# A change to a kernel

A Trainium2 kernel in raw Bass. Each change is traced through the code before it is run; then its result is given, and at the end why.

## The inputs

The reference program's inputs, by name, type and shape:

~~~text
x: float32 [3125, 64]
src: int32 [100000]
dst: int32 [100000]
edge_attr_64: float32 [100000, 64]
edge_type_8: int32 [100000]
edge_weight: float32 [100000]
L0_gnn_W0: float32 [64, 64]
L0_gnn_b0: float32 [64]
L0_gnn_a0: float32 [1, 128]
L0_gnn_ab0: float32 [1]
L0_gnn_W1: float32 [64, 64]
L0_gnn_b1: float32 [64]
L0_gnn_a1: float32 [1, 128]
L0_gnn_ab1: float32 [1]
L0_gnn_W2: float32 [64, 64]
L0_gnn_b2: float32 [64]
L0_gnn_a2: float32 [1, 128]
L0_gnn_ab2: float32 [1]
L1_gnn_u: float32 [16, 64]
L1_gnn_W1a: float32 [128, 128]
L1_gnn_b1a: float32 [128]
L1_gnn_W1b: float32 [128, 64]
L1_gnn_b1b: float32 [64]
L1_gnn_W2a: float32 [192, 128]
L1_gnn_b2a: float32 [128]
L1_gnn_W2b: float32 [128, 64]
L1_gnn_b2b: float32 [64]
L2_gnn_weight: float32 [8, 64, 64]
L2_gnn_self_loop_w: float32 [64, 64]
L3_gnn_W1p: float32 [128, 64]
L3_gnn_b1p: float32 [128]
L3_gnn_W1n: float32 [128, 64]
L3_gnn_b1n: float32 [128]
L3_gnn_W2p: float32 [64, 128]
L3_gnn_b2p: float32 [64]
L3_gnn_W2n: float32 [64, 128]
L3_gnn_b2n: float32 [64]
~~~

## The kernel

This version passes the check below. Parts that the changes do not touch are left out, as marked.

~~~python
import concourse.bass as bass
from concourse import mybir
from contextlib import ExitStack, contextmanager
FP32 = mybir.dt.float32
FP16 = mybir.dt.float16
BF16 = mybir.dt.bfloat16
UINT8 = mybir.dt.uint8
INT32 = mybir.dt.int32
INT16 = mybir.dt.int16
ALU = mybir.AluOpType
ACT = mybir.ActivationFunctionType
AX = mybir.AxisListType
P = 128
N = 3125
E = 100000
D = 64
H = 128
RELS = 8
TN = 125
NT = N // TN
NPAD = NT * P
ET = 784
EPAD = ET * P
NB = 5
# ... lines 25 to 29 left out
SLOTS = 3
SPAN = 81
BINS = -(-N // SPAN)
NTRIPLE = BINS // SLOTS
# ... lines 34 to 40 stand in the diff
RING = 3
MARK_LOADS = 5
EARLY_MARKS = 2
FILL = 5
# ... lines 45 to 77 left out
    at = {}
# ... lines 79 to 95 left out
def semaphores(nc, tag):
    held = []
    def sem(name):
        held.append(nc.alloc_semaphore(f"{tag}_{name}"))
        return held[-1]
# ... lines 101 to 103 left out
class Chain:
    def __init__(self, eng, sem):
        self.eng, self.sem, self.n = eng, sem, 0
    def link(self, ins):
        self.n += 1
        ins.then_inc(self.sem, 1)
        self.eng.wait_ge(self.sem, self.n)
def bin_rows(b):
    row = lambda n: n // TN * P + n % TN
    first, last = row(b * SPAN), row(min(b * SPAN + SPAN, N) - 1)
# ... lines 114 to 117 left out
def bin_parts(b):
    first, end = bin_rows(b)
    edge = min(end, (first // P + 1) * P)
    return [(m, stop - start, start // P, start % P) for m, start, stop in
            ((0, first, edge), (edge - first, edge, end)) if stop > start]
# ... lines 123 to 125 left out
class Program:
    def __init__(self, nc, ctx, dram):
        self.nc, self.ctx, self.dram = nc, ctx, dram
        sb = self.sb
        self.x = sb("x", [P, NT, D])
        self.h = sb("h", [P, NT, D])
        self.acc = sb("acc", [P, NT, FIELD])
        self.ident = sb("ident", [P, P])
        self.ident16 = sb("ident16", [P, P], FP16)
        self.lane = sb("lane", [P, RELS])
        self.minus_lane = sb("minus_lane", [P, 1])
        self.bin_lane = sb("bin_lane", [P, BIN_ROWS])
        self.bin_first = sb("bin_first", [P, BINS])
        self.all_rows = sb("all_rows", [P, NT, P], INT16)
# ... lines 140 to 146 stand in the diff
        self.per_node = sb("per_node", [P, 4, NT])
        self.var = sb("var", [P, NT, 2])
        self.std = sb("std", [P, NT, 2])
        self.ones = sb("ones", [P, P])
        self.z = sb("z", [P, NT, ZROW])
        self.table = sb("table", [P, NT, H])
# ... lines 153 to 156 left out
        self.big = sb("big", [P, NT, H])
# ... lines 158 to 161 left out
        self.psum = ctx.enter_context(nc.psum_tensor("psum", [P, 8, 512], FP32))
        dram_rows = lambda name, rows, cols: nc.dram_tensor(name, (rows, cols), FP32, kind="Internal").ap()
        self.slots = dram_rows("slots", NSLOT, REC)
# ... lines 165 to 171 left out
        sb = self.sb
# ... lines 173 to 177 left out
    def sb(self, name, shape, dtype=FP32):
        return self.ctx.enter_context(self.nc.sbuf_tensor(name, shape, dtype))
# ... lines 180 to 186 left out
def setup(k):
    nc, d = k.nc, k.dram
    with ExitStack() as ctx, semaphores(nc, "su") as sem:
        sb = lambda name, shape, dt=FP32: ctx.enter_context(nc.sbuf_tensor(name, shape, dt))
# ... lines 191 to 195 left out
        with nc.Block() as block:
            @block.sync
            def _(sp):
                sp.dma_start(k.x[:, :, :], d["x"].rearrange("(t p) f -> p t f", p=P)).then_inc(loaded, 16)
                for name, source in weight_sources(d).items():
                    sp.dma_start(k.weight[name][:, :], source).then_inc(weights, 16)
# ... lines 202 to 217 left out
            def _(dve):
                v = nc.vector
                v.memset(k.big[:, :, :], 0.0).then_inc(cleared, 1)
# ... lines 221 to 233 left out
def edge_slots(k, meta):
    nc, d = k.nc, k.dram
    with ExitStack() as ctx, semaphores(nc, "es") as sem:
        sb = lambda name, shape, dt=FP32: ctx.enter_context(nc.sbuf_tensor("es_" + name, shape, dt))
# ... lines 238 to 247 left out
        below, link, diag = sb("below", [P, P]), sb("link", [P, P]), sb("diag", [P, P])
        row, prev = sb("row", [1, 2 * P]), sb("prev", [P, 1])
        total, before = sb("total", [P, 1]), sb("before", [P, 2])
        lane_f, tiles_f = sb("lane_f", [P, 1]), sb("tiles_f", [P, 1])
# ... lines 252 to 254 left out
        with nc.Block() as block:
# ... lines 256 to 262 left out
            def _(act):
# ... lines 264 to 266 left out
                for c in range(0, NCHUNK, FILL):
                    to = k.slots[c * SLOTS * P:(c + FILL) * SLOTS * P, :]
                    act.dma_start(to.rearrange("(p s) f -> p (s f)", p=P), flat[:, 0:per]).then_inc(k.filled, 16)
# ... lines 270 to 278 left out
            def _(dve):
# ... lines 280 to 297 left out
                dve.sem_inc(row_in, 1)
# ... lines 299 to 303 left out
                dve.sem_inc(row_in, 1)
# ... lines 305 to 325 left out
                dve.sem_inc(row_in, 1)
# ... lines 327 to 329 left out
                for i in range(NT + 1):
                    if i < NT:
                        if i >= 2:
                            dve.wait_ge(chosen, i - 1)
                        v.tensor_scalar(mask[:, i % 2, :], key[:, :], i + 1.0, None, ALU.is_equal).then_inc(masked, 1)
# ... lines 335 to 348 left out
                dve.sem_inc(row_in, 1)
                triple = pair
                magic_round(v, chain, triple[:, :], d_bin[:, :], 1.0 / SLOTS, -0.33)
                chain.link(v.scalar_tensor_tensor(dst[:, :], triple[:, :], -float(SLOTS), d_bin[:, :], ALU.mult, ALU.add))
                chain.link(v.scalar_tensor_tensor(rank[:, :], rank[:, :], float(SLOTS), dst[:, :], ALU.mult, ALU.add))
                chain.link(v.scalar_tensor_tensor(pair[:, :], triple[:, :], float(NT), s_tile[:, :], ALU.mult, ALU.add))
                chain.link(v.tensor_scalar(pair[:, :], pair[:, :], float(SLOTS * P), -float(SLOTS), ALU.mult, ALU.add))
# ... lines 356 to 360 left out
                chain.link(v.tensor_scalar(before[:, 0:1], before[:, 0:1], LEFT - 1.0, None, ALU.add))
                chain.link(v.scalar_tensor_tensor(last_key[:, :], last_key[:, :], before[:, 0:1], scratch[:, :],
                                                  ALU.add, ALU.mult))
# ... lines 364 to 370 stand in the diff
            @block.tensor
            def _(pe):
# ... lines 373 to 422 left out
        at = slice(y * MARK_LOADS, (y + 1) * MARK_LOADS)
# ... lines 424 to 427 left out
        sb = lambda name, shape, dt=FP32: ctx.enter_context(nc.sbuf_tensor("ek_" + name, shape, dt))
# ... lines 429 to 507 left out
def build_counts(k, att, meta):
    nc = k.nc
    PS_SETS = 3
    with ExitStack() as ctx:
        sb = lambda name, shape, dt=FP32: ctx.enter_context(nc.sbuf_tensor("bc_" + name, shape, dt))
# ... lines 513 to 516 left out
        sem = ctx.enter_context(semaphores(nc, "bc"))
        first_ready, first_used = sem("first_ready"), sem("first_used")
        more_ready, more_used = sem("more_ready"), sem("more_used")
        summed, evacuated, above_ready, fence = sem("summed"), sem("evacuated"), sem("above_ready"), sem("fence")
# ... lines 521 to 536 left out
        zero_out = sem("zero_out")
# ... lines 538 to 566 left out
        with nc.Block() as block:
            @block.vector
            def _(dve):
# ... lines 570 to 580 left out
                dve.sem_inc(more_used, 1)
                done, blocks = block_count(dve)
                for at in range(NWIN):
# ... lines 584 to 588 left out
                    with dve.Fori(0, steps) as i:
                        dve.wait_ge(more_used, before + i)
                        dve.sem_inc(fence, 1)
# ... lines 592 to 594 left out
            def _(pe):
# ... lines 596 to 601 left out
                def edge_products(g, j, mark_sum):
                    job, bank = side_job(g, j)
# ... lines 604 to 606 left out
                    for t in range(BATCH):
                        last = nc.tensor.matmul(k.psum[:, bank, t * P:(t + 1) * P], attr[j][:, t * P:(t + 1) * P],
                                                k.weight["W1a_edge"][:, :], start=t == 0, stop=True,
                                                skip_group_check=True)
# ... lines 611 to 625 left out
                for at in range(NWIN):
# ... lines 627 to 629 left out
                    if at >= PS_SETS:
                        pe.wait_ge(evacuated, at + 1 - PS_SETS)
# ... lines 632 to 634 left out
                    with pe.Fori(0, steps) as i:
                        pe.wait_ge(more_ready, before + i)
                        pe.sem_inc(fence, 1)
                        products(y, more_s, more_t, False, more_used)
                    nc.regs_add(done, done, steps)
                    if not sides(g, w):
                        pe.wait_ge(more_used, before + steps)
                        pe.sem_inc(summed, 1)
# ... lines 643 to 650 left out
            def _(act):
                def take_window(g, w):
# ... lines 653 to 656 left out
                    nc.scalar.activation(count_cols(g)[:, :, w * WIN:(w + 1) * WIN],
                                         ps[(g * GROUP_WIN + w) % PS_SETS].rearrange("p (t c) -> p t c", c=WIN),
                                         ACT.Copy)\
                        .then_inc(evacuated, 1)
                def take_rec(g, j):
                    job, bank = side_job(g, j)
# ... lines 663 to 672 left out
                def take_marks(g, i, job, bank):
# ... lines 674 to 677 left out
                    nc.scalar.activation(marks[:, a * P:b * P], k.psum[0:GROUP, bank, 0:(b - a) * P], ACT.Copy)\
                        .then_inc(side_taken, 1)
                def find_above(g):
                    act.wait_ge(evacuated, (g + 1) * GROUP_WIN)
# ... lines 682 to 691 left out
                    find_above(g)
                for i in range(NMARK):
                    take_marks(NGROUP - 1, i, *last_marks(i))
# ... lines 695 to 702 stand in the diff
                        if first < ET:
                            pool.wait_ge(direct_made, g * DIRECT + j + 1)
                            for t in range(BATCH):
# ... lines 706 to 712 stand in the diff
            def _(sp):
                by_source = att.counts.rearrange("(t p) c -> p t c", p=P)
                def load_attr(g, j):
# ... lines 716 to 727 left out
                def store_counts(g):
                    sp.wait_ge(evacuated, (g + 1) * GROUP_WIN)
# ... lines 730 to 750 left out
def attention_layer(k, layer, att):
    nc = k.nc
    tag, last_layer = f"a{layer}", layer == 2
    PER_BANK = 7
    with ExitStack() as ctx, semaphores(nc, tag) as sem:
        sb = lambda name, shape, dt=FP32: ctx.enter_context(nc.sbuf_tensor(f"{tag}_{name}", shape, dt))
# ... lines 757 to 774 left out
        RESULT = D + 1 if last_layer else D + 3
# ... lines 776 to 781 left out
        with nc.Block() as block:
# ... lines 783 to 815 left out
            def _(dve):
                v, chain = nc.vector, Chain(dve, step)
                for sm in (raised, masked, used):
                    dve.sem_inc(sm, NQ)
                v.memset(shifts[:, :], 0.0)
                if not last_layer:
# ... lines 822 to 831 left out
                    dve.sem_inc(w_ready, 1)
# ... lines 833 to 852 left out
                v.scalar_tensor_tensor(shifts[0:GROUP, NGROUP:2 * NGROUP], d_group[:, :], SLOPE, e_max[:, :],
                                       ALU.mult, ALU.subtract).then_inc(shift_step, 1)
                dve.wait_ge(shift_step, 2)
                v.tensor_copy(shifts_t[:, :], k.psum[0:2 * NGROUP, 7, 0:P]).then_inc(shift_step, 1)
# ... lines 857 to 915 left out
            def _(pe):
                pe.wait_ge(shift_step, 1)
                nc.tensor.transpose(k.psum[0:2 * NGROUP, 7, 0:P], shifts[:, :], k.ident[:, :]).then_inc(shift_step, 1)
                def add_up(s, c):
                    pe.wait_ge(masked, s * NQ + c + 1 + NQ)
                    for a in range(CUTS[c], CUTS[c + 1], BANK):
                        b = min(a + BANK, N)
                        last = nc.tensor.matmul(sums[:, a:b], k.z[:, s, 0:D + 1], probs[:, a:b], start=s == 0, stop=True,
                                                skip_group_check=True)
# ... lines 925 to 933 left out
                for t in range(NT):
                    at = (t % PER_BANK) * RESULT
                    to, tile = k.psum[0:TN, t // PER_BANK, at:at + RESULT], sums_t[:, t * TN:(t + 1) * TN]
# ... lines 937 to 951 left out
def edge_pass(k, tag, kind, pieces, table, width, cols):
# ... lines 953 to 955 left out
    ROW_SLOTS, DST_SLOTS, MSG_SLOTS, SUM_SLOTS = 8, 4, 4, 3
    edges, relations = kind == "edges", kind == "relations"
    HOT_SLOTS = 2 if relations else 8
    KEY_BANKS = 2 if edges or relations else 0
    LOOKUPS = [c for c in range(NCHUNK) if by_lookup(c) or not relations]
# ... lines 961 to 965 left out
    slots = lambda a, c: a[:, c * SLOTS:(c + 1) * SLOTS]
    with ExitStack() as ctx, semaphores(nc, tag) as sem:
        sb = lambda name, shape, dt=FP32: ctx.enter_context(nc.sbuf_tensor(f"{tag}_{name}", shape, dt))
        described, spelled, hot_made, looked_up = sem("described"), sem("spelled"), sem("hot_made"), sem("looked_up")
        key_taken, rows_taken, msg_made, dst_made = sem("key_taken"), sem("rows_taken"), sem("msg_made"), sem("dst_made")
        added, evacuated, step = sem("added"), sem("evacuated"), sem("step")
        rec_in = [sem(f"rec_in{y}") for y in range(LOADS)]
        rows_in = [sem(f"rows_in{y}") for y in range(ROW_SLOTS)]
        left_in, left_idx, left_rows = sem("left_in"), sem("left_idx"), sem("left_rows")
        left_hot, left_msg, left_sum, left_step = sem("left_hot"), sem("left_msg"), sem("left_sum"), sem("left_step")
        left_free, fence, weighed, squared = sem("left_free"), sem("fence"), sem("weighed"), sem("squared")
        hot_io = [sem(f"hot_io{y}") for y in range(HOT_SLOTS)]
        found = FIELD if edges else width
        hot_dst = sb("hot_dst", [P, DST_SLOTS, SLOTS, BIN_ROWS])
        if edges:
            rec = sb("rec", [P, LOADS, FILL * SLOTS, REC])
            sums = sb("sums", [P, SUM_SLOTS, SLOTS, FIELD])
            square = sb("square", [P, 2, SLOTS * P])
        if relations:
            rows = sb("rows", [P, ROW_SLOTS, SLOTS, width])
            key_rows = sb("key_rows", [P, 2, SLOTS * P], FP16)
            hot_src = sb("hot_src", [P, 2, RELS, SLOTS * P], BF16)
# ... lines 988 to 991 left out
            msg = sb("msg", [P, MSG_SLOTS, SLOTS, cols])
        if kind == "near":
# ... lines 994 to 1007 stand in the diff
            if relations:
                return k.psum[:, 2 + 2 * (n % 2):4 + 2 * (n % 2), :]
            return k.psum[:, KEY_BANKS + n % ROW_BANKS, 0:SLOTS * found].rearrange("p (s c) -> p s c", c=found)
        def sum_bank(j):
            return k.psum[0:BIN_ROWS, 6 + j % 2, 0:SLOTS * wide].rearrange("p (w c) -> p w c", c=wide)
        with nc.Block() as block:
            @block.sync
            def _(sp):
                def place(j):
                    sp.wait_ge(evacuated, j + 1)
                    for b in bins_of(j):
# ... lines 1019 to 1024 stand in the diff
                            n = LOOKUP_NO[c]
# ... lines 1026 to 1031 stand in the diff
                            sp.wait_ge(rows_taken, (b - LOADS + 1) * FILL)
                        done = b * FILL - (LOADS + 1) * FILL
                        if done >= NT and done % NT == 0:
                            place(done // NT - 1)
                            placed_to = done // NT
                        first = b * FILL * SLOTS * P
                        source = k.slots[first:first + FILL * SLOTS * P, :]
                        sp.dma_start(rec[:, b % LOADS, :, :].rearrange("p (c s) f -> p c (s f)", s=SLOTS),
                                     source.rearrange("(c p s) f -> p c (s f)", p=P, s=SLOTS)).then_inc(rec_in[b % LOADS], 16)
# ... lines 1041 to 1046 left out
                elif not relations:
                    for n in range(len(LOOKUPS)):
                        if n >= HOT_SLOTS:
                            sp.wait_ge(looked_up, n - HOT_SLOTS + 1)
                        done = n - HOT_SLOTS - LOOK_AHEAD - 3
                        if done >= NT and done % NT == 0:
# ... lines 1053 to 1067 stand in the diff
                    for s in range(SLOTS):
                        at = c * SLOTS + s
                        pool.indirect_dma_start(rows[:, n % ROW_SLOTS, s, 0:width], None, table,
                                                bass.IndirectOffsetOnAxis(k.slot_rel[:, at:at + 1], 0))\
# ... lines 1072 to 1081 stand in the diff
                def describe(b):
                    got = rec[:, b % LOADS, :, :]
                    at = slice(b * FILL * SLOTS, (b + 1) * FILL * SLOTS)
# ... lines 1085 to 1089 left out
                    v.tensor_tensor(by_chunk(k.slot_dst[:, at]), by_chunk(got[:, :, H + 4]), from_bin, ALU.subtract)
                    v.tensor_copy(k.slot_w[:, at, :], got[:, :, H + 1:H + 3])
                    v.scalar_tensor_tensor(k.slot_rel[:, at], got[:, :, H + 3], float(RELS), got[:, :, H + 5],
                                           ALU.mult, ALU.add)
                    chain.link(v.tensor_tensor(k.slot_lo[:, at], got[:, :, H + 3], first, ALU.subtract))
                    v.scalar_tensor_tensor(k.slot_key[:, at], got[:, :, H + 5], float(P), k.slot_lo[:, at],
# ... lines 1096 to 1105 left out
                def hot_target(c):
                    if c >= DST_SLOTS:
                        dve.wait_ge(added, c - DST_SLOTS + 1)
                    to = hot_dst16 if relations and looks_up(c) else hot_dst
# ... lines 1110 to 1113 left out
                def weigh(c):
# ... lines 1115 to 1117 left out
                    v.tensor_tensor(factor[:, c % MSG_SLOTS, :, :], got[:, :, D:D + 2], slots(k.slot_w, c), ALU.mult)\
                        .then_inc(weighed, 1)
# ... lines 1120 to 1122 left out
                def message(c):
                    got = looked(c)
                    if edges:
# ... lines 1126 to 1128 left out
                        v.tensor_tensor(sums[:, c % SUM_SLOTS, :, :], got, rec[:, c // FILL % LOADS, part:part + SLOTS, 0:FIELD],
# ... lines 1130 to 1133 left out
                    to = msg[:, c % MSG_SLOTS, :, :].rearrange("p s (a f) -> p s a f", a=2)
                    if kind == "near":
                        by = factor[:, c % MSG_SLOTS, :, :]
                        dve.wait_ge(weighed, c + 1)
                        x = got[:, :, 0:D].unsqueeze(2).broadcast_to([P, SLOTS, 2, D])
                    else:
# ... lines 1140 to 1148 stand in the diff
                            hot_source(c)
                if kind == "near":
                    weigh(0)
                for c in range(NCHUNK):
                    if edges and c % FILL == 0 and c // FILL + READ_AHEAD < NCHUNK // FILL:
                        describe(c // FILL + READ_AHEAD)
                    if relations and c + 3 < NCHUNK and looks_up(c + 3):
                        hot_source(c + 3)
                    hot_target(c)
                    if kind == "near" and c + 1 < NCHUNK:
# ... lines 1159 to 1218 stand in the diff
                    n = LOOKUP_NO[c]
                    act.wait_ge(spelled, n + 1)
                    if n >= 2:
# ... lines 1222 to 1238 left out
                def square_key(c):
# ... lines 1240 to 1243 left out
                    nc.scalar.activation(square[:, n % 2, :], key_bank(n), ACT.Square, bias=k.minus_lane[:, 0:1])\
                        .then_inc(squared, 1)
                def hot_source(c):
                    n = LOOKUP_NO[c]
                    act.wait_ge(squared, n + 1)
# ... lines 1249 to 1253 left out
                def evacuate(j):
                    act.wait_ge(added, (j + 1) * NT)
                    if j >= 2:
                        act.wait_ge(placed[j % 2], parts_placed(j % 2, j))
                    nc.scalar.activation(totals[:, j % 2, :, :], sum_bank(j), ACT.Copy).then_inc(evacuated, 1)
                nc.scalar.preload_act_table(ACT.Copy)
                for c in range(-SPELL_AHEAD, NCHUNK):
                    ahead = c + SPELL_AHEAD - 1
                    if edges and c >= 0:
                        rectify(c)
                    if edges and 0 <= ahead < NCHUNK and looks_up(ahead):
                        square_key(ahead)
                    if edges and 0 <= ahead - 1 < NCHUNK and looks_up(ahead - 1):
                        hot_source(ahead - 1)
                    if relations and 0 <= c + 4 < NCHUNK and looks_up(c + 4):
                        take_key(c + 4)
                    if relations and 0 <= c + 1 < NCHUNK and looks_up(c + 1):
                        take_rows(c + 1)
# ... lines 1272 to 1277 stand in the diff
                    n = LOOKUP_NO[c]
                    if edges:
                        pe.wait_ge(described, c // FILL + 1)
                    if n >= KEY_BANKS:
                        pe.wait_ge(key_taken if relations else squared, n - KEY_BANKS + 1)
                    key = k.slot_key if relations else k.slot_lo
                    for s in range(SLOTS):
                        at = c * SLOTS + s
                        last = nc.tensor.matmul(key_bank(n)[:, s * P:(s + 1) * P], key[:, at:at + 1].broadcast_to([P, P]),
                                                k.ident16[:, :], start=s == 0, stop=True, skip_group_check=True)
                    last.then_inc(spelled, 1)
                def look_up(c):
                    n, row = LOOKUP_NO[c], piece_row(c, not relations)
                    if edges or relations:
# ... lines 1292 to 1295 left out
                    if relations:
                        if n >= 2:
                            pe.wait_ge(msg_made, n - 1)
                        for s in range(SLOTS):
                            to = got[:, s // 2, s % 2 * 3 * D:(s % 2 + 1) * 3 * D]
# ... lines 1301 to 1303 left out
                    else:
                        if n >= ROW_BANKS:
                            pe.wait_ge(rows_taken, LOOKUPS[n - ROW_BANKS] + 1)
                        for s in range(SLOTS):
                            for piece in range(3):
                                last = nc.tensor.matmul(got[:, s, :], hot_src[:, n % HOT_SLOTS, s * P:(s + 1) * P],
                                                        pieces[:, row, piece, :], start=s == 0 and piece == 0, stop=True,
                                                        skip_group_check=True)
                    last.then_inc(looked_up, 1)
                def add_up(c):
# ... lines 1314 to 1316 left out
                    if not relations:
                        pe.wait_ge(msg_made if edges else rows_taken, c + 1)
# ... lines 1319 to 1322 left out
                    if i == 0 and j >= 2:
                        pe.wait_ge(evacuated, j - 1)
                    for s in range(SLOTS):
                        to, first, y = sum_bank(j)[:, s, :], i == 0 and s == 0, c % DST_SLOTS
                        if relations and looks_up(c):
                            got = msg[:, LOOKUP_NO[c] % MSG_SLOTS, s, :]
                            nc.tensor.matmul(to, hot_dst16[:, y, s, :], got[:, 0:2 * D], start=first, stop=True,
                                             skip_group_check=True)
                            last = nc.tensor.matmul(to[:, 0:D], hot_dst16[:, y, s, :], got[:, 2 * D:3 * D], start=False,
                                                    stop=True, skip_group_check=True)
                        else:
                            got = rows[:, n % ROW_SLOTS, s, :] if relations else msg[:, c % MSG_SLOTS, s, :]
                            last = nc.tensor.matmul(to[:, 0:D] if relations else to, hot_dst[:, y, s, :], got, start=first, stop=True,
                                                    skip_group_check=True)
                    last.then_inc(added, 1)
                for c in range(-SPELL_AHEAD, NCHUNK):
                    if KEY_BANKS and c + SPELL_AHEAD < NCHUNK and looks_up(c + SPELL_AHEAD):
                        spell(c + SPELL_AHEAD)
                    if 0 <= c + LOOK_AHEAD < NCHUNK and looks_up(c + LOOK_AHEAD):
# ... lines 1342 to 1362 stand in the diff
        self.k, self.tag = k, tag
        self.before = self.load = self.store = self.after = None
# ... lines 1365 to 1372 left out
    def build(self):
        k, nc, tag = self.k, self.k.nc, self.tag
        with ExitStack() as ctx, semaphores(nc, tag) as sem:
            step, staged, turned, copied = sem("step"), sem("staged"), sem("turned"), sem("copied")
            mid_sum, mid_ready, out_sum, taken = sem("mid_sum"), sem("mid_ready"), sem("out_sum"), sem("taken")
# ... lines 1378 to 1384 left out
            width = P if self.cols <= P else 512
# ... lines 1386 to 1390 left out
            ins, turned_in = [k.node_in], [k.node_inT]
            if self.load:
                ins.append(ctx.enter_context(nc.sbuf_tensor(f"{tag}_in", [P, NB, H], FP32)))
                turned_in.append(ctx.enter_context(nc.sbuf_tensor(f"{tag}_inT", [P, NB * P], FP32)))
            with nc.Block() as block:
                @block.vector
                def _(dve):
# ... lines 1398 to 1400 left out
                    if self.load:
                        def load_step(i):
                            if i >= 2:
                                dve.wait_ge(turned, i - 1)
                            self.load(i, ins[i % 2]).then_inc(staged, 1)
                        load_step(0)
                        for i in range(NSTEP):
# ... lines 1408 to 1411 left out
                            dve.wait_ge(taken if self.take else out_sum, i + 1)
# ... lines 1413 to 1419 left out
                def _(pe):
# ... lines 1421 to 1439 left out
                    def multiply(i):
# ... lines 1441 to 1444 left out
                        if i >= OUT_BANKS:
                            pe.wait_ge(taken if self.take else stored, i + 1 - OUT_BANKS)
                        rows = self.w_out.shape[0]
                        source = turned_in[i % 2] if self.w_mid is None else k.node_midT
# ... lines 1449 to 1472 left out
                def _(act):
# ... lines 1474 to 1483 left out
                    if self.load:
                        for i in range(NSTEP):
# ... lines 1486 to 1490 left out
                            if self.take and i:
                                act.wait_ge(out_sum, i)
                                self.take(act, i - 1, out_bank(i - 1)).then_inc(taken, 1)
                        if self.take:
                            act.wait_ge(out_sum, NSTEP)
                            self.take(act, NSTEP - 1, out_bank(NSTEP - 1)).then_inc(taken, 1)
# ... lines 1497 to 1505 left out
                def _(sp):
                    if self.loads:
                        self.loads(sp)
                    if self.step_table:
                        to, source = self.step_table
                        for i in range(NSTEP):
                            sp.wait_ge(taken, i + 1)
                            sp.dma_start(to[:, i * NB:(i + 1) * NB, :], source(i)).then_inc(self.sent[i % 2], 16)
                        for y in range(2):
                            sp.wait_ge(self.sent[y], 16 * len(range(y, NSTEP, 2)))
                    if self.tables:
                        sp.wait_ge(table_ready, 1)
                        for to, source in self.tables:
                            sp.dma_start(to, source).then_inc(written, 16)
                        sp.wait_ge(written, 16 * len(self.tables))
def root(phase, dve):
    dve.sem_inc(phase.root_in, 1)
# ... lines 1523 to 1535 left out
def divide_by_sum(k, chain, out):
    v = k.nc.vector
    rest = k.per_node[:, 0, :]
# ... lines 1539 to 1541 left out
def attention_nodes(k, layer, att):
# ... lines 1543 to 1557 left out
        phase.before = before
    def after(dve, chain):
# ... lines 1560 to 1569 left out
        v.tensor_reduce(k.per_node[0:1, 0, 1:2], k.psum[0:1, 7, 0:P], AX.X, ALU.min).then_inc(phase.fold_in, 1)
# ... lines 1571 to 1575 left out
        dve.sem_inc(phase.fold_in, 1)
# ... lines 1577 to 1579 left out
        first = min(RING, MOVED_NODES[layer])
# ... lines 1581 to 1593 left out
    phase.after = after
# ... lines 1595 to 1615 left out
    phase.before, phase.after = before, after
# ... lines 1617 to 1621 left out
def edge_mean(k):
# ... lines 1623 to 1626 left out
    def before(dve, chain):
# ... lines 1628 to 1632 left out
        dve.sem_inc(phase.root_in, 1)
# ... lines 1634 to 1642 left out
    phase.before, phase.store = before, store
# ... lines 1644 to 1658 left out
    phase.before, phase.after = before, after
# ... lines 1660 to 1663 left out
def relation_table(k, pieces):
    phase, v = NodePhase(k, "rt"), k.nc.vector
    rows = RELS * D * NB // H
    wide = [a[:, 0:rows, :].rearrange("p t c -> p (t c)").rearrange("p (t c) -> p t c", c=RELS * D) for a in (k.big, k.table)]
# ... lines 1668 to 1677 left out
    def store(i, ps):
        value, rest = by_relation(wide[i % 2][:, 0:NB:2, :]), by_relation(k.rel_rest[:, :, :])
        v.tensor_tensor(rest, value, part(i, 0), ALU.subtract).then_inc(phase.inner, 1)
        v.wait_ge(phase.inner, i * 2 + 1)
        v.tensor_copy(part(i, 1), rest).then_inc(phase.inner, 1)
# ... lines 1683 to 1704 left out
    phase.after = after
# ... lines 1706 to 1727 left out
    phase.before, phase.after = before, after
# ... lines 1729 to 1743 left out
    phase.after = after
# ... lines 1745 to 1762 left out
def program(nc, dram, out):
    with ExitStack() as ctx:
# ... lines 1765 to 1772 left out
        with nc.sbuf_tensor("marks_now", [GROUP, NGROUP, NPAD], UINT8) as att.marks_now, semaphores(nc, "am") as sem:
# ... lines 1774 to 1780 left out
        with nc.sbuf_tensor("edge_pieces", [P, NT, 3, FIELD], BF16) as pieces:
# ... lines 1782 to 1785 left out
        with nc.sbuf_tensor("rel_pieces", [P, looked_up, RELS, 3 * D], BF16) as pieces:
            with nc.sbuf_tensor("rel_rest", [P, LOOKED_UP, RELS * D], FP32) as k.rel_rest:
                relation_table(k, pieces)
            edge_pass(k, "rp", "relations", pieces, k.rel_rows, D, D)
        with nc.sbuf_tensor("near_pieces", [P, NT, 3, D + 2], BF16) as pieces:
            with nc.sbuf_tensor("near", [P, NT, D + 2], FP32) as k.near:
                near_table(k, pieces)
            edge_pass(k, "sp", "near", pieces, k.near_rows, D + 2, H)
        with nc.sbuf_tensor("far_pieces", [P, NT, 3, H], BF16) as pieces:
# ... lines 1795 to 1808 left out
    got = {}
# ... lines 1810 to 1842 left out
~~~

## The check

Each version is built for the chip and then run in the instruction-level simulator with its race detector on. The run must end, and the outputs must be finite and agree with the reference within bounds. A version can fail by a data race, a semaphore race, a deadlock, NaN or inf, wrong values, a read of memory that it has not written, or a refusal by the build. The simulator fills memory that was never written with NaN and refuses most reads of bytes that still belong to an earlier tile.

## Change 1, to the kernel above

~~~diff
--- before.py
+++ after.py
@@ -34,7 +34,7 @@
 NCHUNK = NTRIPLE * NT
 NTILE = NCHUNK * SLOTS
 LEFT = NTILE * P
-NSLOT = LEFT + EPAD + P
+NSLOT = LEFT + EPAD + 2 * P
 FIELD = H + 3
 REC = H + 6
 META = REC - H
@@ -140,7 +140,7 @@
         self.tile_first = sb("tile_first", [P, NT, SLOTS])
         self.left_tiles = sb("left_tiles", [1, 1], INT32)
         self.idx = sb("idx", [P, ET_LOADED], INT32)
-        self.zero_idx = sb("zero_idx", [P, 1], INT32)
+        self.zero_idx = sb("zero_idx", [P, 2], INT32)
         self.zero_rec = sb("zero_rec", [P, REC])
         self.dinv = sb("dinv", [P, NT, 2])
         self.d_low = sb("d_low", [P, NT])
@@ -364,7 +364,8 @@
                 chain.link(v.tensor_tensor(pair[:, :], pair[:, :], last_key[:, :], ALU.add))
                 v.tensor_copy(k.idx[:, 0:ET], pair[:, :])
                 chain.link(v.tensor_scalar(lane_f[:, :], k.lane[:, 0:1], float(LEFT), before[:, 1:2], ALU.add, ALU.add))
-                v.tensor_copy(k.zero_idx[:, :], lane_f[:, :])
+                v.tensor_copy(k.zero_idx[:, 0:1], lane_f[:, :])
+                v.tensor_scalar(k.zero_idx[:, 1:2], lane_f[:, :], float(P), None, ALU.add)
                 magic_round(v, chain, tiles_f[:, :], before[:, 1:2], 1.0 / P, 0.498)
                 chain.link(v.tensor_scalar(tiles_f[:, :], tiles_f[:, :], 1.0, None, ALU.max))
                 chain.link(v.tensor_copy(k.left_tiles[:, :], tiles_f[0:1, :]))
@@ -695,8 +696,9 @@
             @block.gpsimd
             def _(pool):
                 pool.wait_ge(k.filled, 16 * (NCHUNK // FILL))
-                pool.indirect_dma_start(k.slots, bass.IndirectOffsetOnAxis(k.zero_idx[:, 0:1], 0),
-                                        k.zero_rec[:, :], None).then_inc(zero_out, 16)
+                for y in range(2):
+                    pool.indirect_dma_start(k.slots, bass.IndirectOffsetOnAxis(k.zero_idx[:, y:y + 1], 0),
+                                            k.zero_rec[:, :], None).then_inc(zero_out, 16)
                 for g in range(NGROUP):
                     for j in range(DIRECT):
                         first = (g * PRE_JOBS + j) * BATCH
@@ -706,7 +708,7 @@
                                 pool.indirect_dma_start(k.slots,
                                                         bass.IndirectOffsetOnAxis(k.idx[:, first + t:first + t + 1], 0),
                                                         rec[:, j, t, :], None).then_inc(scattered[j], 16)
-                pool.wait_ge(zero_out, 16)
+                pool.wait_ge(zero_out, 2 * 16)
                 for j in range(DIRECT):
                     pool.wait_ge(scattered[j], 16 * BATCH * len(range(j, ET // BATCH, PRE_JOBS)))
             @block.sync
@@ -994,14 +996,22 @@
             factor = sb("factor", [P, MSG_SLOTS, SLOTS, 2])
         left_rec, left_f = sb("left_rec", [P, REC]), sb("left_f", [P, 1])
         left_no = sb("left_no", [P, 1], INT32)
-        left_row, left_out = sb("left_row", [P, width]), sb("left_out", [P, FIELD])
-        left_dst = k.big
+        left_row, left_out, left_rest = sb("left_row", [P, width]), sb("left_out", [P, FIELD]), sb("left_rest", [P, FIELD])
+        left_parts = sb("left_parts", [P, 3, FIELD], BF16)
+        left_dst = k.big[:, :, :].rearrange("p t c -> p (t c)").bitcast(BF16)[:, 0:NPAD].rearrange("p (t c) -> p t c", c=P)
+        left_cols = {"edges": FIELD, "relations": D}.get(kind, H)
+        LEFT_BANKS = (NT + 3) // 4
+        LEFT_STEPS = {"edges": 5, "relations": 4, "near": 5, "far": 4}[kind]
         wide = 2 * D if relations else cols
         totals = sb("totals", [BIN_ROWS, 2, SLOTS, wide])
         placed = [sem("placed0"), sem("placed1")]
         bins_of = lambda j: range(j * SLOTS, (j + 1) * SLOTS)
         def parts_placed(y, triples):
             return 16 * sum(len(bin_parts(b)) for j in range(y, triples, 2) for b in bins_of(j))
+        def last_parts():
+            j = NTRIPLE - 1
+            return [(k.acc[at:at + rows_now, tile, 0:wide], totals[m:m + rows_now, j % 2, b % SLOTS, :])
+                    for b in bins_of(j) for m, rows_now, tile, at in bin_parts(b)]
         def key_bank(n):
             return k.psum[:, n % KEY_BANKS, 0:SLOTS * P]
         def row_bank(n):
@@ -1019,6 +1029,10 @@
                         for m, rows_now, tile, at in bin_parts(b):
                             sp.dma_start(k.acc[at:at + rows_now, tile, 0:wide],
                                          totals[m:m + rows_now, j % 2, b % SLOTS, :]).then_inc(placed[j % 2], 16)
+                def place_last():
+                    sp.wait_ge(evacuated, NTRIPLE)
+                    for to, source in last_parts()[0::2]:
+                        sp.dma_start(to, source).then_inc(placed[(NTRIPLE - 1) % 2], 16)
                 def store_hot(b):
                     for c in range(b * FILL, (b + 1) * FILL):
                         if looks_up(c):
@@ -1026,6 +1040,7 @@
                             sp.wait_ge(hot_made, n + 1)
                             sp.dma_start(k.hot_rows[n, :, :], hot_src[:, n % HOT_SLOTS, :]).then_inc(hot_io[n % HOT_SLOTS], 16)
                 placed_to = 0
+                sp.dma_start(left_rec[:, :], k.slots[LEFT:LEFT + P, :]).then_inc(left_in, 16)
                 if edges:
                     for b in range(NCHUNK // FILL):
                         if b >= LOADS:
@@ -1053,15 +1068,19 @@
                             place(done // NT - 1)
                             placed_to = done // NT
                         sp.dma_start(hot_src[:, n % HOT_SLOTS, :], k.hot_rows[n, :, :]).then_inc(hot_io[n % HOT_SLOTS], 16)
-                for j in range(placed_to, NTRIPLE):
+                for j in range(placed_to, NTRIPLE - 1):
                     place(j)
+                place_last()
                 left_count = sp.value_load(k.left_tiles[0:1, 0:1], min_val=1, max_val=EPAD // P)
                 with sp.Fori(0, left_count) as i:
-                    sp.wait_ge(left_free, i + 1)
+                    sp.wait_ge(left_sum, i * LEFT_BANKS + LEFT_BANKS)
                     sp.sem_inc(fence, 1)
-                    sp.dma_start(left_rec[:, :], k.slots[bass.ds(i * P + LEFT, P), :]).then_inc(left_in, 16)
+                    sp.dma_start(left_rec[:, :], k.slots[bass.ds(i * P + LEFT + P, P), :]).then_inc(left_in, 16)
             @block.gpsimd
             def _(pool):
+                pool.wait_ge(left_idx, 1)
+                pool.indirect_dma_start(left_row[:, :], None, table,
+                                        bass.IndirectOffsetOnAxis(left_no[:, 0:1], 0)).then_inc(left_rows, 16)
                 for n, c in enumerate(FETCHES):
                     if n >= ROW_SLOTS:
                         pool.wait_ge(added, FETCHES[n - ROW_SLOTS] + 1)
@@ -1072,10 +1091,12 @@
                             .then_inc(rows_in[n % ROW_SLOTS], 16)
                 left_count = pool.value_load(k.left_tiles[0:1, 0:1], min_val=1, max_val=EPAD // P)
                 with pool.Fori(0, left_count) as i:
-                    pool.wait_ge(left_idx, i + 1)
+                    pool.wait_ge(left_idx, i + 2)
                     pool.sem_inc(fence, 1)
                     pool.indirect_dma_start(left_row[:, :], None, table,
                                             bass.IndirectOffsetOnAxis(left_no[:, 0:1], 0)).then_inc(left_rows, 16)
+                    pool.wait_ge(left_rows, i * 16 + 32)
+                    pool.sem_inc(fence, 1)
             @block.vector
             def _(dve):
                 v, chain = nc.vector, Chain(dve, step)
@@ -1140,9 +1161,49 @@
                         by, x = slots(k.slot_w, c), got.rearrange("p s (a f) -> p s a f", a=2)
                     v.tensor_tensor(to, x, by.unsqueeze(3).broadcast_to([P, SLOTS, 2, D]), ALU.mult)\
                         .then_inc(rows_taken, 1)
+                def left_number():
+                    if relations:
+                        v.scalar_tensor_tensor(left_no[:, :], left_rec[:, H + 3:H + 4], float(RELS),
+                                               left_rec[:, H + 5:H + 6], ALU.mult, ALU.add).then_inc(left_idx, 1)
+                    else:
+                        v.tensor_copy(left_no[:, :], left_rec[:, H + 3:H + 4]).then_inc(left_idx, 1)
+                def left_message(i):
+                    taken = 0
+                    def link(ins):
+                        nonlocal taken
+                        taken += 1
+                        ins.then_inc(left_step, 1)
+                        dve.wait_ge(left_step, i * LEFT_STEPS + taken)
+                        dve.sem_inc(fence, 1)
+                    out = left_out[:, 0:left_cols]
+                    v.tensor_scalar(left_dst, k.all_rows[:, :, :], left_rec[:, H + 4:H + 5], None, ALU.is_equal)\
+                        .then_inc(left_hot, 1)
+                    dve.wait_ge(left_rows, i * 16 + 16)
+                    dve.sem_inc(fence, 1)
+                    if edges:
+                        v.tensor_copy(left_out[:, H:FIELD], left_rec[:, H:FIELD])
+                        link(v.tensor_tensor(left_out[:, 0:H], left_row[:, :], left_rec[:, 0:H], ALU.add))
+                        link(v.tensor_scalar(left_out[:, 0:H], left_out[:, 0:H], 0.0, None, ALU.max))
+                    elif relations:
+                        link(v.tensor_copy(out, left_row[:, :]))
+                    elif kind == "near":
+                        link(v.tensor_tensor(left_out[:, H:H + 2], left_row[:, D:D + 2], left_rec[:, H + 1:H + 3], ALU.mult))
+                        v.tensor_scalar(left_out[:, 0:D], left_row[:, 0:D], left_out[:, H:H + 1], None, ALU.mult)
+                        link(v.tensor_scalar(left_out[:, D:2 * D], left_row[:, 0:D], left_out[:, H + 1:H + 2], None, ALU.mult))
+                    else:
+                        v.tensor_scalar(left_out[:, 0:D], left_row[:, 0:D], left_rec[:, H + 1:H + 2], None, ALU.mult)
+                        link(v.tensor_scalar(left_out[:, D:2 * D], left_row[:, D:2 * D], left_rec[:, H + 2:H + 3], None, ALU.mult))
+                    rest = left_rest[:, 0:left_cols]
+                    link(v.tensor_copy(left_parts[:, 0, 0:left_cols], out))
+                    link(v.tensor_tensor(rest, out, left_parts[:, 0, 0:left_cols], ALU.subtract))
+                    link(v.tensor_copy(left_parts[:, 1, 0:left_cols], rest))
+                    v.tensor_tensor(left_parts[:, 2, 0:left_cols], rest, left_parts[:, 1, 0:left_cols], ALU.subtract)\
+                        .then_inc(left_msg, 1)
                 if edges:
                     for b in range(READ_AHEAD):
                         describe(b)
+                dve.wait_ge(left_in, 16)
+                left_number()
                 if relations:
                     for c in range(3):
                         if looks_up(c):
@@ -1159,60 +1220,31 @@
                         weigh(c + 1)
                     if not relations:
                         message(c)
+                left_count = dve.value_load(k.left_tiles[0:1, 0:1], min_val=1, max_val=EPAD // P)
+                with dve.Fori(0, left_count) as i:
+                    left_message(i)
+                    for y in range(2):
+                        dve.wait_ge(placed[y], parts_placed(y, NTRIPLE))
+                    dve.sem_inc(fence, 1)
+                    for b in range(LEFT_BANKS):
+                        if b == LEFT_BANKS - 1:
+                            dve.wait_ge(left_in, i * 16 + 32)
+                            dve.sem_inc(fence, 1)
+                            left_number()
+                        dve.wait_ge(left_sum, i * LEFT_BANKS + b + 1)
+                        dve.sem_inc(fence, 1)
+                        first, n = 4 * b, min(4, NT - 4 * b)
+                        main = min(left_cols, H)
+                        bank = k.psum[:, b, :].rearrange("p (t c) -> p t c", c=P)
+                        to = k.acc[:, first:first + n, 0:main]
+                        v.tensor_tensor(to, to, bank[:, 0:n, 0:main], ALU.add)
+                    if edges:
+                        v.tensor_tensor(k.acc[:, :, H:FIELD], k.acc[:, :, H:FIELD],
+                                        k.psum[:, 7, 0:NT * 3].rearrange("p (t c) -> p t c", c=3), ALU.add)
                 dve.sem_inc(left_free, 1)
-                dve.wait_ge(evacuated, NTRIPLE)
-                for y in range(2):
-                    dve.wait_ge(placed[y], parts_placed(y, NTRIPLE))
+                dve.wait_ge(left_free, 1)
                 if relations:
                     chain.link(v.tensor_tensor(k.acc[:, :, 0:D], k.acc[:, :, 0:D], k.acc[:, :, D:2 * D], ALU.add))
-                left_count = dve.value_load(k.left_tiles[0:1, 0:1], min_val=1, max_val=EPAD // P)
-                with dve.Fori(0, left_count) as i:
-                    dve.wait_ge(left_in, i * 16 + 16)
-                    dve.sem_inc(fence, 1)
-                    if relations:
-                        v.scalar_tensor_tensor(left_no[:, :], left_rec[:, H + 3:H + 4], float(RELS),
-                                               left_rec[:, H + 5:H + 6], ALU.mult, ALU.add).then_inc(left_idx, 1)
-                    else:
-                        v.tensor_copy(left_no[:, :], left_rec[:, H + 3:H + 4]).then_inc(left_idx, 1)
-                    v.tensor_scalar(left_dst[:, :, :], k.all_rows[:, :, :], left_rec[:, H + 4:H + 5], None, ALU.is_equal)\
-                        .then_inc(left_hot, 1)
-                    dve.wait_ge(left_rows, i * 16 + 16)
-                    dve.sem_inc(fence, 1)
-                    if edges:
-                        v.tensor_copy(left_out[:, H:FIELD], left_rec[:, H:FIELD])
-                        v.tensor_tensor(left_out[:, 0:H], left_row[:, :], left_rec[:, 0:H], ALU.add).then_inc(left_step, 1)
-                        dve.wait_ge(left_step, i * 2 + 1)
-                        v.tensor_scalar(left_out[:, 0:H], left_out[:, 0:H], 0.0, None, ALU.max).then_inc(left_step, 1)
-                        dve.wait_ge(left_step, i * 2 + 2)
-                    elif relations:
-                        v.tensor_copy(left_out[:, 0:D], left_row[:, :]).then_inc(left_step, 1)
-                        dve.wait_ge(left_step, i + 1)
-                    elif kind == "near":
-                        v.tensor_tensor(left_out[:, H:H + 2], left_row[:, D:D + 2], left_rec[:, H + 1:H + 3], ALU.mult)\
-                            .then_inc(left_step, 1)
-                        dve.wait_ge(left_step, i * 2 + 1)
-                        v.tensor_scalar(left_out[:, 0:D], left_row[:, 0:D], left_out[:, H:H + 1], None, ALU.mult)
-                        v.tensor_scalar(left_out[:, D:2 * D], left_row[:, 0:D], left_out[:, H + 1:H + 2], None, ALU.mult)\
-                            .then_inc(left_step, 1)
-                        dve.wait_ge(left_step, i * 2 + 2)
-                    else:
-                        v.tensor_scalar(left_out[:, 0:D], left_row[:, 0:D], left_rec[:, H + 1:H + 2], None, ALU.mult)
-                        v.tensor_scalar(left_out[:, D:2 * D], left_row[:, D:2 * D], left_rec[:, H + 2:H + 3], None, ALU.mult)\
-                            .then_inc(left_step, 1)
-                        dve.wait_ge(left_step, i + 1)
-                    dve.sem_inc(left_msg, 1)
-                    dve.wait_ge(left_sum, i + 1)
-                    dve.sem_inc(fence, 1)
-                    to, main = k.acc, D if relations else H
-                    for b in range(0, NT, 4):
-                        n = min(4, NT - b)
-                        bank = k.psum[:, b // 4, :].rearrange("p (t c) -> p t c", c=P)
-                        last = v.tensor_tensor(to[:, b:b + n, 0:main], to[:, b:b + n, 0:main], bank[:, 0:n, 0:main], ALU.add)
-                    if edges:
-                        last = v.tensor_tensor(k.acc[:, :, H:FIELD], k.acc[:, :, H:FIELD],
-                                               k.psum[:, 7, 0:NT * 3].rearrange("p (t c) -> p t c", c=3), ALU.add)
-                    last.then_inc(left_free, 1)
-                dve.wait_ge(left_free, 2)
             @block.scalar
             def _(act):
                 def take_key(c):
@@ -1272,6 +1304,9 @@
                     if c % NT == 1 and c > NT:
                         evacuate(c // NT - 1)
                 evacuate(NTRIPLE - 1)
+                act.wait_ge(evacuated, NTRIPLE)
+                for to, source in last_parts()[1::2]:
+                    act.dma_start(to, source).then_inc(placed[(NTRIPLE - 1) % 2], 16)
             @block.tensor
             def _(pe):
                 def spell(c):
@@ -1342,21 +1377,27 @@
                         look_up(c + LOOK_AHEAD)
                     if c >= 0:
                         add_up(c)
-                pe.wait_ge(evacuated, NTRIPLE)
                 left_count = pe.value_load(k.left_tiles[0:1, 0:1], min_val=1, max_val=EPAD // P)
                 with pe.Fori(0, left_count) as i:
                     pe.wait_ge(left_hot, i + 1)
                     pe.wait_ge(left_msg, i + 1)
                     pe.sem_inc(fence, 1)
-                    main = D if relations else H
-                    got = left_row if relations else left_out
+                    main = min(left_cols, H)
                     for t in range(NT):
-                        last = nc.tensor.matmul(k.psum[:, t // 4, t % 4 * P:t % 4 * P + main], left_dst[:, t, :],
-                                                left_out[:, 0:main], start=t % 4 == 0, stop=True, skip_group_check=True)
+                        if t // 4 == 6 and t % 4 == 0:
+                            pe.wait_ge(evacuated, NTRIPLE)
+                        for piece in range(3):
+                            last = nc.tensor.matmul(k.psum[:, t // 4, t % 4 * P:t % 4 * P + main], left_dst[:, t, :],
+                                                    left_parts[:, piece, 0:main], start=t % 4 == 0 and piece == 0, stop=True,
+                                                    skip_group_check=True)
+                        if t % 4 == 3:
+                            last.then_inc(left_sum, 1)
                     if edges:
                         for t in range(NT):
-                            last = nc.tensor.matmul(k.psum[:, 7, t * 3:t * 3 + 3], left_dst[:, t, :], left_out[:, H:FIELD],
-                                                    start=t == 0, stop=True, skip_group_check=True)
+                            for piece in range(3):
+                                last = nc.tensor.matmul(k.psum[:, 7, t * 3:t * 3 + 3], left_dst[:, t, :],
+                                                        left_parts[:, piece, H:FIELD], start=t == 0 and piece == 0, stop=True,
+                                                        skip_group_check=True)
                     last.then_inc(left_sum, 1)
 class NodePhase:
     def __init__(self, k, tag):
~~~

### Trace

1. Diff in order.
 - `NSLOT` grows by P, and `zero_idx` becomes [P, 2].
 - `edge_slots` writes two columns of it. Two zero scatters run on `zero_out`, whose wait becomes 32.
 - `left_rest` and `left_parts` are new. `left_dst` becomes a BF16 view of `k.big`. `LEFT_BANKS` and `LEFT_STEPS` are new.
 - The last placement is split between SP and ACT.
 - SP preloads `left_rec`, and its loop waits on `left_sum`.
 - Pool gathers once before its loop and waits for its own gathers.
 - DVE gets `left_number`, `left_message` and a bank-wise add into `acc`. The relations fold moves after the loop.
 - PE multiplies three BF16 pieces and increments `left_sum` per bank.

2. Does the extra prefetched tile hold written records? `BINS` = ceil(3125/81) = 39, `NTRIPLE` = 13, `NCHUNK` = 325, `LEFT` = 325·3·128 = 124800. With L leftovers, the loop runs max(1, ceil(L/128)) times and the last prefetch starts at LEFT + count·128. For L = 0 it reads offsets 128..255; the zeros cover 0..255. For L = 129, count is 2, the read covers 256..383, and the zeros cover 129..384. For L = EPAD the last zero index is LEFT + EPAD + 255 = NSLOT - 1. The two scatters are disjoint, and their float indices stay far below 2^24. The wait `pool.wait_ge(zero_out, 2 * 16)` asks for the full total. How padding edges get their indices stands in left-out lines.

3. `zero_idx` has two writers reading `lane_f`, which a `chain.link` completed. Further linked DVE instructions follow, so both columns are complete before the phase ends.

4. Do the `left_sum` counts agree? NT = 25 gives `LEFT_BANKS` = 7. PE increments at t = 3, 7, 11, 15, 19 and 23, six in all, then once at the end: 7. For edges the seventh follows the bank 7 products. DVE's wait for b = 0 is 7i+1, and for b = 6 it is 7i+7. Bank 7 is therefore read only after its products. SP's wait is 7i+7. In trip 3 that is 28, which matches.

5. `LEFT_STEPS`: edges link 2 + 3 = 5, relations 1 + 3 = 4, near 2 + 3 = 5, far 1 + 3 = 4. In trip 1 of edges the waits are 6..10. Each unlinked write is followed by a linked DVE instruction before it is read. `left_rest` and the pieces are each linked before use; the last piece carries `left_msg`.

6. Prefetch cycle. SP loads `left_rec` and `left_in` becomes 16. DVE writes `left_no`, `left_idx` becomes 1, Pool gathers, and `left_rows` becomes 16. In trip 0 DVE waits for 16, makes the message and passes `left_sum` 1..6. It then waits for `left_in` 32. SP issues that load after `left_sum` 7, which PE reaches without needing DVE's adds. No cycle appears. DVE then makes `left_idx` 2, Pool gathers, and `left_rows` becomes 32. The last trip makes one unused gather, and Pool waits for it itself.

7. Can the prefetch overwrite data still in use? `left_rec` is reloaded only after `left_sum` 7i+7, which follows `left_msg`, which follows the DVE reads. `left_no` is rewritten after DVE has seen the previous gather's full count. `left_row` is rewritten after `left_idx` i+2, a completion on the in-order DVE queue behind the message's reads. `left_parts` and `left_dst` are rewritten after DVE's wait for 7i+7.

8. PSUM: does moving `pe.wait_ge(evacuated, NTRIPLE)` expose a bank? `sum_bank` uses banks 6 and 7. The wait now stands at t = 24, before bank 6 and bank 7 are written. Banks 0..5 served keys and rows. For near and far `add_up` waits `rows_taken` c+1, and for edges `msg_made` c+1, so those readers are done. The relations wait is in left-out lines. DVE reads bank b while PE writes a later bank, which the Trainium skill's PSUM page permits. In the next trip PE waits for `left_msg` i+2, which is behind all the adds.

9. PSUM accumulation: `start=t % 4 == 0 and piece == 0` clears the bank once; later tiles use disjoint columns, so each first piece overwrites and the next two add. Edges do the same in bank 7 with 75 columns. Both operands are BF16; the one-hot is exact, and three pieces keep about fp32 precision.

10. Space and shape: `left_dst` takes 3200 BF16 from a row of 6400. `left_rest` adds 524 bytes and `left_parts` 786. The growth is small, and the total cannot be formed.

11. Placement: j = 12 uses `placed[0]`. SP sends the even parts and ACT the odd ones, both after `evacuated` 13. ACT's earlier wait in `evacuate(12)` counts triples below 12, and these increments cannot precede it. DVE waits for full totals on both semaphores before the first `acc` add.

12. `acc` between trips: trip i+1 reads what trip i wrote on DVE. The linked instructions of `left_message(i+1)` lie between, with completion waits. After the last trip stand `dve.sem_inc(left_free, 1)` and `dve.wait_ge(left_free, 1)`, and then for relations the fold, which reads `acc[:, :, 0:D]`. Is tile 24's add complete? The increment is not attached to the add. The skill's PSUM page warns that an increment on a sequencer-only instruction is no completion signal, and its VectorE page says that a same-engine read after write needs a semaphore. Whether `sem_inc` follows earlier engine work cannot be read from the printed lines. This is the one open edge, in relations only; the other kinds touch nothing more before the block ends.

13. Is the fold's meaning kept? Leftovers add to columns 0:D only, and columns D:2D come from placement. Folding after the adds gives the same sum.

14. Weighing: counts, prefetch, banks and the padded tile all close. The riskiest new access is the relations fold after the loop, which only the own-queue pair `sem_inc(left_free)` and `wait_ge(left_free, 1)` covers. If that increment does not stand behind the add, a data race would come first. The pair sits exactly there as an in-order fence on DVE, so the forecast leans narrowly towards a pass, with a race as the rival.

Verdict before the run: it passes the check (chance of passing: 60 in 100).

### Result

The version failed with a data race.

~~~text
RaceCondition: Single-core race (core 0)
READ(acc) without proper synchronization with prior op WRITE(acc) which is DVE instruction #6052, but this READ is only synchronized with DVE instructions through #6051.
Prior Instruction I-50363 : DVE TensorTensor out=[dt.float32@acc_set:[[3275, 128], [131, 4], [1, 64]]] in=[dt.float32@acc_set:[[3275, 128], [131, 4], [1, 64]], dt.float32@psum_set:[[4096, 128], [128, 4], [1, 64]]] op=AluOpType.add 
Current Instruction I-50403 : DVE TensorTensor wait:S[rp_left_free]>=1 out=[dt.float32@acc_set:[[3275, 128], [131, 25], [1, 64]]] in=[dt.float32@acc_set:[[3275, 128], [131, 25], [1, 64]], dt.float32@acc_set+64:[[3275, 128], [131, 25], [1, 64]]] op=AluOpType.add  update:S[rp_step]++1
~~~

## Trying a fix

Step 12 found this edge. The message's unsynchronized WRITE, DVE #6052, is the bank 0 add; the READ is the fold, waiting only for `rp_left_free` >= 1 from a detached `sem_inc`. Each trip's last add must carry `left_free`, with its count awaited before the loop ends.

~~~diff
--- before.py
+++ after.py
@@ -1238,10 +1238,11 @@
                         bank = k.psum[:, b, :].rearrange("p (t c) -> p t c", c=P)
                         to = k.acc[:, first:first + n, 0:main]
-                        v.tensor_tensor(to, to, bank[:, 0:n, 0:main], ALU.add)
+                        last = v.tensor_tensor(to, to, bank[:, 0:n, 0:main], ALU.add)
                     if edges:
-                        v.tensor_tensor(k.acc[:, :, H:FIELD], k.acc[:, :, H:FIELD],
-                                        k.psum[:, 7, 0:NT * 3].rearrange("p (t c) -> p t c", c=3), ALU.add)
-                dve.sem_inc(left_free, 1)
-                dve.wait_ge(left_free, 1)
+                        last = v.tensor_tensor(k.acc[:, :, H:FIELD], k.acc[:, :, H:FIELD],
+                                               k.psum[:, 7, 0:NT * 3].rearrange("p (t c) -> p t c", c=3), ALU.add)
+                    last.then_inc(left_free, 1)
+                    dve.wait_ge(left_free, i + 1)
+                    dve.sem_inc(fence, 1)
                 if relations:
                     chain.link(v.tensor_tensor(k.acc[:, :, 0:D], k.acc[:, :, 0:D], k.acc[:, :, D:2 * D], ALU.add))
~~~

Trip i makes one completion increment, so `left_free` is i + 1 exactly when its last add is done, and DVE's in-order queue puts the earlier adds behind it. The next increment follows the wait, so no count races. DVE waits on its own finished work, so no cycle appears, and no SBUF is added. The remaining risk is a fault in the near or far pass, or in left-out lines, that the race hid. Chance of passing: 85 in 100.

The patched version passed the check.

The run confirms the edge that step 12 left open; the patched version was not run on a chip. The patch cures the fault and keeps the change. "Each trip's last add must carry `left_free`" is too strong: in relations, one completion increment behind the last trip's adds, awaited before the fold, would do. The patch gives up DVE starting the next trip's `left_dst` while the last add is in flight, in every kind.

## Why change 1 failed

The rule on the skill's PSUM and VectorE pages decides it: where no wait or drain for the work stands before it, a completion increment has to sit on an engine instruction or on a drain, and same-engine order does not make a read after write safe. In the passing kernel the relations fold stood before the loop, behind the `placed` waits, so it read no sum that the loop had written, and the loop's last add carried `left_free`.

Chip harm is unclear. The VectorE page measured one intervening DVE op as enough, and six adds follow the one for b = 0. The b = 6 add directly precedes the fold, yet the fold reaches tile 24 only after 24 · 64 = 1536 elements.

The trace in hindsight. Step 12 reached the place and cited both skill rules, then left the matter open: "Whether `sem_inc` follows earlier engine work cannot be read from the printed lines". Step 14 then leaned on the pair as "an in-order fence on DVE", which nothing in the trace supported.

The cited rules decide it, since the increment hangs on no add. The removed code showed the contrast: `last.then_inc(left_free, 1)` on the add itself. `Chain.link` has the same form, `ins.then_inc(self.sem, 1)`.

Step 12 also asked only about tile 24's add. A walk back from the fold to the last DVE completion that a DVE wait covered finds all seven adds unproven. The `left_idx` increment of the last `left_number` comes after six of them, but only Pool waits for it.

The recounted numbers hold: seven `left_sum` increments per trip, 5, 4, 5 and 4 links, 524 and 786 bytes, and zeros up to NSLOT - 1.

To carry over. When a change moves a same-engine read behind a loop that writes its operand, check that the read waits, directly or through another engine's wait, on an increment attached to the last writing instruction, or to a later one on the same in-order engine queue, or on a drain behind it. A bare `sem_inc` followed by a wait on the same engine proves no completion.
